# A change to a kernel

A Trainium2 kernel in raw Bass. Each change is traced through the code before it is run; then its result is given, and at the end why.

## The inputs

From the reference program:

~~~python
kernel_name = 'mk_recurrent_d4_jaxref_r8_51d1ce'
~~~

The reference program's inputs, by name, type and shape:

~~~text
L0_attn_x: float32 [16, 256, 128]
L0_attn_mask: bool [256, 256]
L0_attn_Wq: float32 [128, 128]
L0_attn_Wk: float32 [128, 128]
L0_attn_Wv: float32 [128, 128]
L0_attn_Wout: float32 [128, 128]
L0_ffn_Win: float32 [128, 64]
L0_ffn_bin_: float32 [64]
L0_ffn_W1: float32 [64, 16]
L0_ffn_b1: float32 [64, 16]
L0_ffn_W2: float32 [64, 16]
L0_ffn_b2: float32 [64]
L0_ffn_Wout: float32 [64, 128]
L0_ffn_bout: float32 [128]
L1_attn_W_q: float32 [128, 128]
L1_attn_b_q: float32 [128]
L1_attn_W_k: float32 [128, 128]
L1_attn_b_k: float32 [128]
L1_attn_W_v: float32 [128, 128]
L1_attn_b_v: float32 [128]
L1_attn_W_o: float32 [128, 128]
L1_attn_b_o: float32 [128]
L1_ffn_Ws: float32 [8, 128]
L1_ffn_bs: float32 [8]
L1_ffn_W1: float32 [8, 128, 128]
L1_ffn_b1: float32 [8, 128]
L1_ffn_W2: float32 [8, 128, 128]
L1_ffn_b2: float32 [8, 128]
L2_attn_ln_g: float32 [128]
L2_attn_ln_b: float32 [128]
L2_attn_W_in: float32 [128, 512]
L2_attn_conv_w: float32 [256, 1, 4]
L2_attn_conv_b: float32 [256]
L2_attn_W_xp: float32 [256, 40]
L2_attn_W_dt: float32 [8, 256]
L2_attn_dt_bias: float32 [256]
L2_attn_A_log: float32 [256, 16]
L2_attn_D_skip: float32 [256]
L2_attn_W_out: float32 [256, 128]
L2_ffn_Wr: float32 [128, 16]
L2_ffn_br: float32 [16]
L2_ffn_W1: float32 [16, 128, 512]
L2_ffn_b1: float32 [16, 512]
L2_ffn_W2: float32 [16, 512, 128]
L2_ffn_b2: float32 [16, 128]
L3_attn_Wq: float32 [128, 128]
L3_attn_bq: float32 [128]
L3_attn_Wk: float32 [128, 128]
L3_attn_bk: float32 [128]
L3_attn_Wv: float32 [128, 128]
L3_attn_bv: float32 [128]
L3_attn_Wg: float32 [128, 1]
L3_attn_bg: float32 [1]
L3_ffn_wqkv: float32 [2, 128, 1536]
L3_ffn_q_scale: float32 [2, 64]
L3_ffn_k_scale: float32 [2, 64]
L3_ffn_wo: float32 [2, 512, 128]
L3_ffn_ln_g: float32 [2, 128]
L3_ffn_ln_b: float32 [2, 128]
L3_ffn_w1: float32 [2, 128, 682]
L3_ffn_b1: float32 [2, 682]
L3_ffn_w2: float32 [2, 341, 128]
L3_ffn_b2: float32 [2, 128]
~~~

## The kernel

This version passes the check below. Parts that the changes do not touch are left out, as marked.

~~~python
import concourse.bass as bass
from concourse import mybir
from contextlib import ExitStack
from collections import namedtuple
import numpy as np
F32 = mybir.dt.float32
BF16 = mybir.dt.bfloat16
ALU = mybir.AluOpType
ACT = mybir.ActivationFunctionType
AX = mybir.AxisListType
D = 128
SEQ = 256
NB = 2
T = NB * SEQ
TT = T // 128
# ... lines 16 to 20 left out
DEPTH, LH, LD, WIN = 2, 8, 64, 64
# ... lines 22 to 27 left out
PEN_SCALE = 1.0e16
# ... lines 29 to 37 left out
CONSTS = [("ident", 128), ("mean", 128), ("ones", 128), ("before", 128), ("sumsel", 128), ("bd8", 128), ("bd64", 128),
          ("unpad", 4 * 128), ("decrow", SEQ), ("dectok", 2), ("rank8", E1), ("rank16", E2),
          ("dist", 2 * SEQ), ("qcos", SEQ), ("qsin", SEQ), ("kcos", SEQ), ("ksin", SEQ), ("rot", 128),
# ... lines 41 to 55 left out
class Link:
    def __init__(self, eng, sem):
        self.eng, self.sem, self.n = eng, sem, 0
    def __call__(self, ins):
        self.n += 1
        ins.then_inc(self.sem, 1)
        self.eng.wait_ge(self.sem, self.n)
        return ins
# ... lines 64 to 79 left out
LINKS = "act_link dve_link pool_link "
# ... lines 81 to 84 left out
def ln_scalar(nc, act, s, c, PB, link, n=0):
# ... lines 86 to 88 left out
    link(nc.scalar.activation(c.lnr[:], PB[:, 1, :], ACT.Ln, bias=c.eps))
    nc.scalar.activation(c.lnr[:], c.lnr[:], ACT.Exp, scale=-0.5).then_inc(s.ln_rstd, 1)
def ln_vector(nc, dve, s, c, src, dst, PB, link, n=0):
# ... lines 92 to 96 left out
    link(nc.vector.scalar_tensor_tensor(out=c.lnt[:], in0=PB[:, 1, :], scalar=c.eps, in1=c.lnt[:], op0=ALU.add, op1=ALU.mult))
    link(nc.vector.scalar_tensor_tensor(out=c.lnt[:], in0=c.lnt[:], scalar=-3.0, in1=c.lnr[:], op0=ALU.add, op1=ALU.mult))
# ... lines 99 to 101 left out
    link(nc.vector.scalar_tensor_tensor(out=tmp, in0=tmp, scalar=-2.0, in1=recip, op0=ALU.add, op1=ALU.mult))
    return nc.vector.scalar_tensor_tensor(out=dst, in0=num, scalar=-1.0, in1=tmp, op0=ALU.mult, op1=ALU.mult)
def gate_scalar(nc, act, s, c, link):
    link(nc.scalar.activation(c.ga[:], c.Y[:], ACT.Abs))
    link(nc.scalar.activation(c.ga[:], c.ga[:], ACT.Exp, scale=-1.0))
    nc.scalar.activation(c.ga[:], c.ga[:], ACT.Ln, bias=c.one).then_inc(s.gate_log, 1)
# ... lines 108 to 120 left out
UNITS = NH * NB
# ... lines 122 to 134 left out
def turned_on_scalar(m, masked):
    return masked or m % 2 == 1
# ... lines 137 to 139 left out
def att_tensor(nc, pe, s, c, w, b, PB, w_out, fill=None):
# ... lines 141 to 147 left out
        last = nc.tensor.matmul(PB[:, 0, t * 128:(t + 1) * 128], c.XN[:, t * 128:(t + 1) * 128], w.v,
                                start=True, stop=True)
# ... lines 150 to 153 left out
    for i in range(STEPS):
        if i < UNITS and i % 2 == 0:
            if i + 2 > SBANKS:
                pe.wait_ge(s.scores_read, i + 2 - SBANKS)
            for qt in range(2):
                for u in (i, i + 1):
                    g, sq, j = unit(u)
                    q0 = sq * SEQ + qt * 128
                    last = nc.tensor.matmul(PB[:, u % SBANKS, qt * SEQ:(qt + 1) * SEQ], b.QP[32 * j:32 * j + 32, g, q0:q0 + 128],
                                            b.KP[32 * j:32 * j + 32, g, sq * SEQ:(sq + 1) * SEQ], start=True, stop=True)
# ... lines 164 to 175 left out
        if 0 <= m < UNITS and m % 2 == 0:
# ... lines 177 to 180 left out
            for kt in range(2):
                for u in (m, m + 1):
                    g, sq, j = unit(u)
                    last = nc.tensor.matmul(PB[32 * j:32 * j + 32, 7, sq * SEQ:(sq + 1) * SEQ],
                                            b.VT[:, 2 * sq + kt, 4 * g + j, :], b.PT[:, u % BUFS, kt, :],
                                            start=kt == 0, stop=kt == 1, tile_position=(0, 32 * j))
            last.then_inc(s.ctx_ready, 2)
        g = group_at(i, LAG_D)
        if g is not None:
            pe.wait_ge(s.ctx_copied, g + 1)
            if g:
                pe.wait_ge(s.den_taken, g)
            nc.tensor.matmul(PB[:, 6, :], c.sumsel, b.OS[:, g % 2, :], start=True, stop=True).then_inc(s.den_ready, 1)
        if fill and i >= UNITS + LAG_T:
            fill(i - UNITS - LAG_T)
    if fill:
        for k in range(STEPS - UNITS - LAG_T, 9):
            fill(k)
    for g in range(NG):
        pe.wait_ge(s.ctx_scaled, g + 1)
        last = nc.tensor.matmul(PB[:, 0, :], w_out[:, g * 128:(g + 1) * 128], b.Z[:, g, :], start=g == 0, stop=g == NG - 1)
    last.then_inc(s.att_ready, 1)
def copy_queries(nc, act, s, b, PB, bias, masked):
    for g in range(NG):
        act.wait_ge(s.q_ready, g + 1)
        nc.scalar.activation(b.QP[:, g, :], PB[:, g, :], ACT.Identity, scale=float(DH) ** -0.5,
                             bias=bias[:, g:g + 1] if masked else 0.0).then_inc(s.q_copied, 1)
def att_scalar(nc, act, s, c, b, PB, link, masked, fill=None):
    for i in range(STEPS):
        m = i - LAG_P
        if 0 <= m < UNITS and turned_on_scalar(m, masked):
            act.wait_ge(s.probT_ready, m + 1)
            if m >= BUFS:
                act.wait_ge(s.ctx_ready, m - BUFS + 1)
            nc.scalar.activation(b.PT[:, m % BUFS].rearrange("p k q -> p (k q)"), PB[:, SBANKS + m % TBANKS, :],
                                 ACT.Copy).then_inc(turned_done(s, m)[0], 1)
        if i < UNITS:
            act.wait_ge(s.max_taken, i + 1)
            if i >= BUFS:
                act.wait_ge(s.probT_ready, i - BUFS + 1)
            for qt in range(2):
                src = b.TS[:, i % TBUFS, qt, :] if masked else PB[:, i % SBANKS, qt * SEQ:(qt + 1) * SEQ]
                last = nc.scalar.activation(b.PP[:, i % BUFS, qt, :], src, ACT.Exp, scale=-1.0, bias=b.MX[:, i % BUFS, qt:qt + 1])
            last.then_inc(s.exp_done, 1)
        g = group_at(i, LAG_O)
        if g is not None:
            act.wait_ge(s.ctx_ready, GU * (g + 1))
            if g >= 2:
                act.wait_ge(s.ctx_scaled, g - 1)
            nc.scalar.activation(b.OS[:, g % 2, :], PB[:, 7, :], ACT.Copy).then_inc(s.ctx_copied, 1)
        g = group_at(i, LAG_D)
        if g is not None:
            act.wait_ge(s.den_ready, g + 1)
            nc.scalar.activation(b.LG[:], PB[:, 6, :], ACT.Ln).then_inc(s.den_logged, 1)
            act.wait_ge(s.den_logged, g + 1)
            if g >= 2:
                act.wait_ge(s.ctx_scaled, g - 1)
            nc.scalar.activation(b.RG[:, g % 2, :], b.LG[:], ACT.Exp, scale=-1.0).then_inc(s.recip_ready, 1)
            act.wait_ge(s.recip_ready, g + 1)
        if fill and i >= UNITS + LAG_T:
            fill(i - UNITS - LAG_T)
    if fill:
        for k in range(STEPS - UNITS - LAG_T, 9):
            fill(k)
def copy_keys_values(nc, dve, s, w, b, PB, masked):
    for g in range(NG):
        dve.wait_ge(s.k_ready, g + 1)
        if masked:
            nc.vector.tensor_scalar(b.KP[:, g, :], PB[:, 4 + g, :], w.bk[:, g:g + 1], -1.0, ALU.add, ALU.mult).then_inc(s.k_copied, 1)
        else:
            nc.vector.tensor_scalar(b.KP[:, g, :], PB[:, 4 + g, :], -1.0, None, ALU.mult).then_inc(s.k_copied, 1)
    dve.wait_ge(s.zeroed, 1)
    dve.wait_ge(s.v_ready, 1)
    vt = b.VT[:].rearrange("p t h c -> p (t h) c")[:, :, 0:DH]
    vp = PB[:, 0, :].rearrange("p (a c) -> p a c", c=DH)
    if masked:
        for t in range(TT):
            last = nc.vector.tensor_tensor(b.VT[:, t, :, 0:DH], PB[:, 0, t * 128:(t + 1) * 128].rearrange("p (h c) -> p h c", c=DH),
                                           w.bv.rearrange("p (h c) -> p h c", c=DH), ALU.add)
        last.then_inc(s.v_copied, 1)
# ... lines 261 to 268 stand in the diff
            dve.wait_ge(s.probT_ready, m + 1)
            if m >= BUFS:
                dve.wait_ge(s.ctx_ready, m - BUFS + 1)
            nc.vector.tensor_copy(b.PT[:, m % BUFS].rearrange("p k q -> p (k q)"),
                                  PB[:, SBANKS + m % TBANKS, :]).then_inc(turned_done(s, m)[0], 1)
        if i < UNITS:
            g, sq, j = unit(i)
            dve.wait_ge(s.scores_ready, i + 1)
            src = PB[:, i % SBANKS, :].rearrange("p (t k) -> p t k", k=SEQ)
# ... lines 278 to 283 stand in the diff
                src = b.TS[:, i % TBUFS]
            nc.vector.tensor_reduce(b.MX[:, i % BUFS, :], src, AX.X, ALU.min).then_inc(s.max_taken, 1)
        g = group_at(i, LAG_D + 1)
        if g is not None:
            dve.wait_ge(s.recip_ready, g + 1)
            if g:
                dve.wait_ge(s.ctx_scaled, g)
            nc.vector.tensor_tensor(b.DT[:], PB[:, 6, :], b.RG[:, g % 2, :], ALU.mult).then_inc(s.den_taken, 1)
def att_gpsimd(nc, pool, s, b, link):
    link(nc.gpsimd.memset(b.VT[:], 0.0))
    nc.gpsimd.memset(b.VT[:, :, :, DH:DH + 1].rearrange("p t h c -> p (t h) c"), 1.0).then_inc(s.zeroed, 1)
    for g in range(NG):
        pool.wait_ge(s.den_taken, g + 1)
        link(nc.gpsimd.tensor_scalar(b.DT[:], b.DT[:], -1.0, 2.0, ALU.mult, ALU.add))
        link(nc.gpsimd.tensor_tensor(b.DT[:], b.DT[:], b.RG[:, g % 2, :], ALU.mult))
        nc.gpsimd.tensor_tensor(b.Z[:, g, :], b.OS[:, g % 2, :], b.DT[:], ALU.mult).then_inc(s.ctx_scaled, 1)
L0_SEMS = LN_SEMS + ATT_SEMS + GATE_SEMS + LINKS + "hid_ready hid_done ffn_ready y_ready "
def layer0(nc, c, w, PB):
    with ExitStack() as ctx:
        s = semaphores(nc, ctx, L0_SEMS)
        s = s._replace(scores_read=s.exp_done)
        b = att_buffers(nc, ctx, "l0", H=[2, T])
        with nc.Block() as block:
            @block.tensor
            def _(pe):
                ln_tensor(nc, pe, s, c, c.X[:], PB)
                def hidden_layer(i):
                    if i > 8:
                        return
                    if i < 8:
                        if i >= 2:
                            pe.wait_ge(s.hid_done, i - 1)
                        else:
                            pe.wait_ge(s.exp_done, UNITS)
                        nc.tensor.matmul(PB[:, 2 + i % 2, :], w.w1[:, i * 128:(i + 1) * 128], c.XN[:],
                                         start=True, stop=True).then_inc(s.hid_ready, 1)
                    if i:
                        pe.wait_ge(s.hid_done, i)
                        nc.tensor.matmul(PB[:, 1, :], w.w2[:, (i - 1) * 128:i * 128], b.H[:, (i - 1) % 2, :],
                                         start=i == 1, stop=i == 8).then_inc(s.ffn_ready, 1)
                att_tensor(nc, pe, s, c, w, b, PB, w.out, hidden_layer)
            @block.scalar
            def _(act):
                link = Link(act, s.act_link)
                act.preload_act_table_set(EXP_LN)
                ln_scalar(nc, act, s, c, PB, link)
                def hidden_layer(i):
                    if i < 8:
                        act.wait_ge(s.hid_ready, i + 1)
                        if i >= 2:
                            act.wait_ge(s.ffn_ready, i - 1)
                        nc.scalar.activation(b.H[:, i % 2, :], PB[:, 2 + i % 2, :], ACT.Relu, bias=w.b1c[:, i:i + 1]).then_inc(s.hid_done, 1)
                copy_queries(nc, act, s, b, PB, None, False)
                att_scalar(nc, act, s, c, b, PB, link, False, hidden_layer)
                act.wait_ge(s.y_ready, 1)
                gate_scalar(nc, act, s, c, link)
            @block.vector
            def _(dve):
                link = Link(dve, s.dve_link)
                ln_vector(nc, dve, s, c, c.X[:], c.XN[:], PB, link).then_inc(s.xn_ready, 1)
                copy_keys_values(nc, dve, s, w, b, PB, False)
                att_vector(nc, dve, s, c, b, PB, link, False)
                dve.wait_ge(s.att_ready, 1)
                dve.wait_ge(s.xn_ready, 1)
                link(nc.vector.tensor_tensor(c.S[:], PB[:, 0, :], c.XN[:], ALU.add))
                dve.wait_ge(s.ffn_ready, 8)
                nc.vector.tensor_scalar(c.Y[:], PB[:, 1, :], w.bout, None, ALU.add).then_inc(s.y_ready, 1)
                dve.wait_ge(s.y_ready, 1)
                gate_vector(nc, dve, s, c, link)
            @block.gpsimd
            def _(pool):
                att_gpsimd(nc, pool, s, b, Link(pool, s.pool_link))
        clear(nc, s)
L1_SEMS = (LN_SEMS + LINKS + "q_ready qf_relu qf_ready kv_ready kv_biased kf_ready kvsum_ready "
           "kvsum_masked num_ready den_ready recip_ready ctx_scaled att_ready att_done ones_set "
           "logits_ready logits_shifted route_exp pmax_ready route_ready pmaxT_ready routeT_ready xp_ready "
           "routeT_copied keep_ready hid_ready hid_done ffn_ready y_ready count_ready count_taken yT_ready saved ")
def layer1(nc, c, w, r, it, x_mid, s_mid, PB):
    with ExitStack() as ctx:
        s = semaphores(nc, ctx, L1_SEMS)
        b = buffers(nc, ctx, "l1", QF=[T], KV=[TT, 257], KM=[NB, 128], KS=[NB, 128], RG=[T], LG=[T], CT=[T], DN=[T],
                    LO=[TT, E1], EX=[TT, E1], OH=[TT, E1], WK=[TT, E1], M1=[TT], SM=[TT], PX=[TT, 128],
                    XP=[T], OT=[T], PEN=[T, BF16], H=[2, T])
        with nc.Block() as block:
            @block.tensor
            def _(pe):
                ln_tensor(nc, pe, s, c, c.X[:], PB)
                pe.wait_ge(s.xn_ready, 1)
                for t in range(TT):
                    last = nc.tensor.matmul(PB[:, 0, t * E1:(t + 1) * E1], c.XN[:, t * 128:(t + 1) * 128], w.s,
                                            start=True, stop=True)
                last.then_inc(s.logits_ready, 1)
                for t in range(TT):
                    last = nc.tensor.matmul(PB[:, 2 + t // 2, t % 2 * 256:t % 2 * 256 + 256],
                                            c.XN[:, t * 128:(t + 1) * 128], w.kv, start=True, stop=True)
                last.then_inc(s.kv_ready, 1)
                nc.tensor.matmul(PB[:, 1, :], w.q, c.XN[:], start=True, stop=True).then_inc(s.q_ready, 1)
                pe.wait_ge(s.kf_ready, 1)
                for sq in range(NB):
                    for t in range(2):
                        last = nc.tensor.matmul(PB[:, 4 + sq, 0:129], b.KV[:, 2 * sq + t, 0:128], b.KV[:, 2 * sq + t, 128:257],
                                                start=t == 0, stop=t == 1)
                last.then_inc(s.kvsum_ready, 1)
                pe.wait_ge(s.pmax_ready, 1)
                pe.wait_ge(s.route_ready, 1)
                for t in range(TT):
                    last = nc.tensor.transpose(PB[:, 0, t * 128:(t + 1) * 128], b.PX[:, t, :], c.ident)
                last.then_inc(s.pmaxT_ready, 1)
                for t in range(TT):
                    last = nc.tensor.transpose(PB[0:E1, 2, t * 128:(t + 1) * 128], b.OH[:, t, :], c.ident)
                last.then_inc(s.routeT_ready, 1)
                pe.wait_ge(s.qf_relu, 1)
                for t in range(TT):
                    o = PB[:, 1, t * E1:(t + 1) * E1]
                    nc.tensor.matmul(o, c.before, b.OH[:, t, :], start=True, stop=t == 0)
                    for u in range(t):
                        nc.tensor.matmul(o, c.ones, b.OH[:, u, :], start=False, stop=u == t - 1)
                for t in range(TT):
                    last = nc.tensor.matmul(PB[:, 1, TT * E1:TT * E1 + E1], c.ones, b.OH[:, t, :], start=t == 0, stop=t == TT - 1)
                last.then_inc(s.count_ready, 1)
                pe.wait_ge(s.kvsum_masked, 1)
                pe.wait_ge(s.qf_ready, 1)
                for sq in range(NB):
                    last = nc.tensor.matmul(PB[:, 6, sq * SEQ:(sq + 1) * SEQ], b.KM[:, sq, :], b.QF[:, sq * SEQ:(sq + 1) * SEQ],
                                            start=True, stop=True)
                last.then_inc(s.num_ready, 1)
                for sq in range(NB):
                    last = nc.tensor.matmul(PB[:, 7, sq * SEQ:(sq + 1) * SEQ], b.KS[:, sq, :], b.QF[:, sq * SEQ:(sq + 1) * SEQ],
                                            start=True, stop=True)
                last.then_inc(s.den_ready, 1)
                pe.wait_ge(s.xp_ready, 1)
                pe.wait_ge(s.keep_ready, 1)
                for e in range(E1 + 1):
                    if e < E1:
                        if e >= 2:
                            pe.wait_ge(s.hid_done, e - 1)
                        nc.tensor.matmul(PB[:, 4 + e % 2, :], w.w1[:, e * 128:(e + 1) * 128], b.XP[:], start=True, stop=False)
                        nc.tensor.matmul(PB[:, 4 + e % 2, :], c.identb[0:E1, e:e + 1].broadcast_to([E1, 128]), b.PEN[0:E1, :],
                                         start=False, stop=True).then_inc(s.hid_ready, 1)
                    if e:
                        pe.wait_ge(s.hid_done, e)
                        nc.tensor.matmul(PB[:, 3, :], w.w2[:, (e - 1) * 128:e * 128], b.H[:, (e - 1) % 2, :],
                                         start=e == 1, stop=False).then_inc(s.ffn_ready, 1)
                nc.tensor.matmul(PB[:, 3, :], w.b2[0:E1, :], b.OT[0:E1, :], start=False, stop=True).then_inc(s.ffn_ready, 1)
                pe.wait_ge(s.ctx_scaled, 1)
                pe.wait_ge(s.count_taken, 1)
                nc.tensor.matmul(PB[:, 1, :], w.o, b.CT[:], start=True, stop=True).then_inc(s.att_ready, 1)
                pe.wait_ge(s.y_ready, 1)
                for t in range(TT):
                    last = nc.tensor.transpose(PB[:, 0, t * 128:(t + 1) * 128], c.Y[:, t * 128:(t + 1) * 128], c.ident)
                last.then_inc(s.yT_ready, 1)
            @block.scalar
            def _(act):
                link = Link(act, s.act_link)
# ... lines 438 to 446 left out
                link(nc.scalar.activation(b.LG[:], PB[:, 7, :], ACT.Ln, bias=c.aeps))
                nc.scalar.activation(b.RG[:], b.LG[:], ACT.Exp, scale=-1.0).then_inc(s.recip_ready, 1)
# ... lines 449 to 454 left out
            def _(dve):
                link = Link(dve, s.dve_link)
# ... lines 457 to 482 left out
                for sq in range(NB):
                    nc.vector.tensor_tensor(b.KM[:, sq, :], PB[:, 4 + sq, 0:128], c.bd8, ALU.mult)
                    last = nc.vector.tensor_scalar(b.KS[:, sq, :], c.bd8, PB[:, 4 + sq, 128:129], None, ALU.mult)
# ... lines 486 to 514 left out
            def _(pool):
                nc.gpsimd.memset(b.KV[:, :, 256:257].rearrange("p t o -> p (t o)"), 1.0).then_inc(s.ones_set, 1)
                pool.wait_ge(s.qf_relu, 1)
                nc.gpsimd.tensor_tensor(b.QF[:].rearrange("p (s n) -> p s n", n=SEQ), b.QF[:].rearrange("p (s n) -> p s n", n=SEQ),
                                        c.decrow.unsqueeze(1).broadcast_to([128, NB, SEQ]), ALU.mult).then_inc(s.qf_ready, 1)
        clear(nc, s)
def place_tokens(nc, r, tiles, y_mid):
    with ExitStack() as ctx:
        s = semaphores(nc, ctx, "dve_link places_ready scattered")
        off = ctx.enter_context(nc.sbuf_tensor("off", [128, E1], F32))
        pos = ctx.enter_context(nc.sbuf_tensor("pos", [128, tiles], F32))
        idx = ctx.enter_context(nc.sbuf_tensor("idx", [128, tiles], mybir.dt.int32))
        with nc.Block() as block:
            @block.vector
            def _(dve):
                link = Link(dve, s.dve_link)
# ... lines 531 to 533 left out
                link(nc.vector.tensor_tensor(r.route[:], r.route[:], off[:].unsqueeze(1).broadcast_to([128, tiles, E1]), ALU.mult))
# ... lines 535 to 537 left out
            def _(pool):
                pool.wait_ge(s.places_ready, 1)
                for t in range(tiles):
                    pool.indirect_dma_start(out=y_mid, out_offset=bass.IndirectOffsetOnAxis(ap=idx[:, t:t + 1], axis=0),
                                            in_=r.y[:, t, :], in_offset=None).then_inc(s.scattered, 16)
                pool.wait_ge(s.scattered, 16 * tiles)
# ... lines 544 to 551 left out
def layer2(nc, c, w, wf, PB):
    with ExitStack() as ctx:
        s = semaphores(nc, ctx, L2_SEMS)
        b = buffers(nc, ctx, "l2", XM=[T], XI=[2, NB, TAPS - 1 + SEQ], XC=[2, T], ZS=[2, T], DL=[2, T], DU=[2, T],
# ... lines 556 to 559 left out
        def hid_wait(eng, k):
            if k % 2:
                eng.wait_ge(s.hid_odd, (k + 1) // 2)
            else:
                eng.wait_ge(s.hid_even, k // 2 + 1)
        with nc.Block() as block:
# ... lines 566 to 634 left out
            def _(act):
                link = Link(act, s.act_link)
# ... lines 637 to 653 left out
                nc.scalar.activation(b.EE[:], b.EE[:], ACT.Exp, scale=-1.0).then_inc(s.dt_exp, 1)
                act.preload_act_table_set(LN)
                act.wait_ge(s.dt_u, 1)
                nc.scalar.activation(b.DU[:], b.UU[:], ACT.Ln).then_inc(s.dt_log, 1)
# ... lines 658 to 670 left out
                for n in range(NS):
                    if n >= 2:
                        act.wait_ge(s.state_ready, n - 1)
                    for k in range(2):
                        last = nc.scalar.activation(b.DA[:, n % 2, k, :].rearrange("p (s t) -> p s t", t=SEQ)[:, :, 1:SEQ],
                                                    b.DL[:, k, :].rearrange("p (s t) -> p s t", t=SEQ)[:, :, 1:SEQ],
                                                    ACT.Exp, scale=c.aneg[:, k * NS + n:k * NS + n + 1])
# ... lines 678 to 690 left out
            def _(dve):
                link = Link(dve, s.dve_link)
# ... lines 693 to 743 left out
                nc.vector.tensor_scalar(b.UU[:], b.EE[:], 1.0, None, ALU.add).then_inc(s.dt_u, 1)
                dve.wait_ge(s.dt_u, 1)
                link(nc.vector.scalar_tensor_tensor(out=b.EE[:], in0=b.UU[:], scalar=-1.0, in1=b.EE[:], op0=ALU.add, op1=ALU.subtract))
                dve.wait_ge(s.dt_log, 1)
                link(nc.vector.tensor_tensor(b.EE[:], b.DU[:], b.EE[:], ALU.subtract))
                nc.vector.scalar_tensor_tensor(out=b.DL[:], in0=b.DL[:], scalar=0.0, in1=b.EE[:], op0=ALU.max,
                                               op1=ALU.add).then_inc(s.delta_ready, 1)
                dve.wait_ge(s.delta_ready, 1)
                dve.wait_ge(s.silu_x, 2)
                link(nc.vector.tensor_tensor(b.DU[:], b.DL[:], b.XC[:], ALU.mult))
                def hidden(k):
                    dve.wait_ge(s.hid_ready, k + 1)
                    if k >= 4:
                        dve.wait_ge(s.ffn_ready, k - 3)
                    nc.vector.tensor_scalar(b.H[:, k % 4, :], PB[:, HID_BANKS[k % 3], :], w.b1[:, k:k + 1], 0.0,
                                            ALU.add, ALU.max).then_inc(s.hid_odd, 1)
                def weigh(e):
                    dve.wait_ge(s.bank_done, e + 1)
                    dve.wait_ge(s.gateT_ready, e + 1)
                    nc.vector.tensor_tensor(b.YB[:, e % 2, :], b.YB[:, e % 2, :], PB[:, 6, :], ALU.mult).then_inc(s.weighted, 1)
                for n in range(NS):
                    dve.wait_ge(s.b_ready, n + 1)
                    nc.vector.tensor_tensor(b.DB[:, n % 2, :, :], b.DU[:], PB[:, 0, :].unsqueeze(1).broadcast_to([128, 2, T]),
                                            ALU.mult).then_inc(s.drive_ready, 1)
                    hidden(HTILES * n + 1)
                    dve.wait_ge(s.drive_ready, n + 1)
                    dve.wait_ge(s.decay_ready, n + 1)
                    if n >= 2:
                        dve.wait_ge(s.part_ready, n - 1)
                    nc.vector.tensor_tensor_scan(b.ST[:, n % 2].rearrange("p k t -> p (k t)"), b.DA[:, n % 2].rearrange("p k t -> p (k t)"),
                                                 b.DB[:, n % 2].rearrange("p k t -> p (k t)"), 0.0, ALU.mult, ALU.add).then_inc(s.state_ready, 1)
                    dve.wait_ge(s.state_ready, n + 1)
                    hidden(HTILES * n + 3)
                    if n:
                        weigh(n - 1)
                dve.wait_ge(s.y_summed, 1)
                for k in range(2):
                    last = nc.vector.scalar_tensor_tensor(out=b.YA[:, k, :], in0=b.XC[:, k, :], scalar=w.dskip[:, k:k + 1],
                                                          in1=b.YA[:, k, :], op0=ALU.mult, op1=ALU.add)
                link(last)
                nc.vector.tensor_tensor(b.EE[:], b.YA[:], b.ZS[:], ALU.mult).then_inc(s.y_gated, 1)
                weigh(E2 - 1)
                dve.wait_ge(s.mamba_ready, 1)
                link(nc.vector.tensor_tensor(c.S[:], PB[:, 0, :], c.XN[:], ALU.add))
                dve.wait_ge(s.acc_done, E2)
                gate_vector(nc, dve, s, c, link)
            @block.gpsimd
            def _(pool):
                link = Link(pool, s.pool_link)
                for k in range(2):
                    nc.gpsimd.memset(b.XI[:, k, :, 0:TAPS - 1], 0.0)
                last = nc.gpsimd.memset(b.DA[:].rearrange("p a k (s t) -> p (a k s) t", t=SEQ)[:, :, 0:1], 0.0)
                last.then_inc(s.pads_set, 1)
                def add_bank(e):
                    pool.wait_ge(s.weighted, e + 1)
                    if e == 0:
                        nc.gpsimd.tensor_copy(c.Y[:], b.YB[:, 0, :]).then_inc(s.acc_done, 1)
                    else:
                        nc.gpsimd.tensor_tensor(c.Y[:], c.Y[:], b.YB[:, e % 2, :], ALU.add).then_inc(s.acc_done, 1)
                    pool.wait_ge(s.acc_done, e + 1)
                pool.wait_ge(s.gates_ready, 1)
                for n in range(NS):
                    if n >= 2:
                        pool.wait_ge(s.gateT_ready, n - 1)
                    nc.gpsimd.tensor_copy(b.GS[:, n % 2], b.OA[:, :, n:n + 1].broadcast_to([128, TT, 128])).then_inc(s.gate_spread, 1)
                    pool.wait_ge(s.state_ready, n + 1)
                    pool.wait_ge(s.c_copied, n + 1)
                    cn = b.CN[:, n % 2, :].unsqueeze(1).broadcast_to([128, 2, T])
                    out = b.CH if n else b.YA
                    nc.gpsimd.tensor_tensor(out[:], b.ST[:, n % 2], cn, ALU.mult).then_inc(s.part_ready, 1)
                    pool.wait_ge(s.part_ready, n + 1)
                    if n:
                        last = nc.gpsimd.tensor_tensor(b.YA[:], b.YA[:], b.CH[:], ALU.add)
                        if n < NS - 1:
                            link(last)
                        else:
                            last.then_inc(s.y_summed, 1)
                        add_bank(n - 1)
# ... lines 822 to 834 stand in the diff
                ln_tensor(nc, pe, s, c, c.X[:], PB)
                pe.wait_ge(s.xn_ready, 1)
                nc.tensor.matmul(PB[:, 2, :], w.grow, c.XN[:], start=True, stop=True)
                for t in range(TT):
                    last = nc.tensor.matmul(PB[:, 3, t:t + 1], c.XN[:, t * 128:(t + 1) * 128], w.gcol, start=True, stop=True)
                last.then_inc(s.gate_ready, 1)
                pe.wait_ge(s.gate_raw, 1)
                att_tensor(nc, pe, s, c, w, b, PB, c.unpad)
            @block.scalar
            def _(act):
                link = Link(act, s.act_link)
                act.preload_act_table_set(EXP_LN)
                ln_scalar(nc, act, s, c, PB, link)
                act.wait_ge(s.gate_raw, 1)
                link(nc.scalar.activation(b.GU[:], b.GA[:], ACT.Abs))
                link(nc.scalar.activation(b.GU[:], b.GU[:], ACT.Exp, scale=-1.0))
                act.preload_act_table_set(LN)
                nc.scalar.activation(b.GU[:], b.GU[:], ACT.Ln, bias=c.one).then_inc(s.gate_exp, 1)
                act.preload_act_table_set(EXP_LN)
                act.wait_ge(s.gate_u, 1)
                link(nc.scalar.activation(b.GJ[:], b.GU[:, 0:T], ACT.Exp))
                nc.scalar.activation(b.GI[:], b.GU[:, T:T + TT], ACT.Exp).then_inc(s.gi_ready, 1)
                act.wait_ge(s.gi_ready, 1)
                link(nc.scalar.activation(b.PI[:], b.GI[:], ACT.Exp, scale=-float(np.log(SEQ - 2)), bias=c.pow))
# ... lines 859 to 866 stand in the diff
            def _(dve):
                link = Link(dve, s.dve_link)
                ln_vector(nc, dve, s, c, c.X[:], c.XN[:], PB, link).then_inc(s.xn_ready, 1)
                dve.wait_ge(s.gate_ready, 1)
                nc.vector.tensor_scalar(b.GA[:, 0:T], PB[:, 2, :], w.bg, None, ALU.add)
                nc.vector.tensor_scalar(b.GA[:, T:T + TT], PB[:, 3, 0:TT], w.bg, None, ALU.add).then_inc(s.gate_raw, 1)
                dve.wait_ge(s.gate_raw, 1)
                dve.wait_ge(s.gate_exp, 1)
                nc.vector.scalar_tensor_tensor(out=b.GU[:], in0=b.GA[:], scalar=0.0, in1=b.GU[:], op0=ALU.min,
                                               op1=ALU.subtract).then_inc(s.gate_u, 1)
                copy_keys_values(nc, dve, s, w, b, PB, True)
# ... lines 878 to 908 stand in the diff
            "probT_copied ctx_ready ctx_recip ctx_scaled o_ready x_added hn_ready gate_in_ready gelu_done val_ready hid_ready "
            "out_ready layer_done ")
NW = SEQ // WIN
NT = LI // 128
FT = [(0, 128), (128, 128), (256, HIDL - 256)]
def layer3_ffn(nc, c, ws, PB):
    with ExitStack() as ctx:
        s = semaphores(nc, ctx, L3F_SEMS)
        b = buffers(nc, ctx, "l3f", HS=[NB, SEQ], HN=[T], RW=[2, T], SQ=[2, T], C1=[2, T], C2=[2, T], NR=[2, T], RN=[2, T],
                    QK=[2 * NT, T], VL=[NB, 3, LI], MX=[NW], SH=[2, T], PP=[2, T], PT=[2, T], OF=[NT, T], LG=[T], DT=[T],
                    RG=[2, T], G=[3, T], HH=[3, T])
        F = c.XN
        U, A = 2 * NT, NT * NB
        with nc.Block() as block:
            @block.tensor
            def _(pe):
                for l in range(DEPTH):
                    w, u0, a0 = ws[l], l * U, l * A
                    pe.wait_ge(s.shift_done, 2 * l + 1)
                    hs = b.HS[:].rearrange("p s t -> p (s t)")
                    for u in range(U + 1):
                        if u < U:
                            if u >= 2:
                                pe.wait_ge(s.raw_copied, u0 + u - 1)
                            nc.tensor.matmul(PB[:, u % 2, :], w.qkv[:, u * 128:(u + 1) * 128], hs, start=True, stop=True).then_inc(s.raw_ready, 1)
                        if u < NB * 3:
                            sq, o = divmod(u, 3)
                            if u >= 2:
                                pe.wait_ge(s.v_copied, NB * 3 * l + u - 1)
                            t0 = sq * SEQ + o * WIN
                            nc.tensor.matmul(PB[:, 6 + u % 2, :], hs[:, t0:t0 + 128], w.qkv[:, 2 * LI:3 * LI], start=True, stop=True).then_inc(s.v_ready, 1)
                        if u:
                            v = u - 1
                            if v >= 2:
                                pe.wait_ge(s.norm_taken, u0 + v - 1)
                                pe.wait_ge(s.sin_done, u0 + v - 1)
                            pe.wait_ge(s.raw_copied, u0 + v + 1)
                            nc.tensor.matmul(PB[:, 4 + v % 2, :], c.rotq[l] if v < NT else c.rotk[l], b.RW[:, v % 2, :],
                                             start=True, stop=True).then_inc(s.rot_ready, 1)
                            pe.wait_ge(s.squared, u0 + v + 1)
                            nc.tensor.matmul(PB[:, 2 + v % 2, :], c.bd64, b.SQ[:, v % 2, :], start=True, stop=True).then_inc(s.norm_ready, 1)
                    pe.wait_ge(s.v_copied, NB * 3 * (l + 1))
                    pe.wait_ge(s.norm_taken, u0 + U)
                    pe.wait_ge(s.sin_done, u0 + U)
                    pe.wait_ge(s.qk_ready, u0 + U)
                    for m in range(A + 3):
                        if m < A:
                            hp, sq = divmod(m, NB)
                            if m >= 2:
                                pe.wait_ge(s.win_shifted, a0 + m - 1)
                            for win in range(NW):
                                q0 = sq * SEQ + win * WIN
                                k0 = q0 - WIN if win else q0
                                for h in range(2):
                                    r = slice(LD * h, LD * h + LD)
                                    last = nc.tensor.matmul(PB[r, m % 2, win * 128:win * 128 + 2 * WIN], b.QK[r, hp, q0:q0 + WIN],
                                                            b.QK[r, NT + hp, k0:k0 + 2 * WIN], start=win == 0, stop=False,
                                                            skip_group_check=True)
                            last = nc.tensor.matmul(PB[:, m % 2, :], c.identb, c.windowb, start=False, stop=True, skip_group_check=True)
                            last.then_inc(s.win_ready, 1)
                        v = m - 2
                        if 0 <= v < A:
                            pe.wait_ge(s.prob_ready, a0 + v + 1)
                            if v >= 2:
                                pe.wait_ge(s.probT_copied, a0 + v - 1)
                            for win in range(NW):
                                last = nc.tensor.transpose(PB[:, 2 + v % 2, win * 128:(win + 1) * 128],
                                                           b.PP[:, v % 2, win * 128:(win + 1) * 128], c.ident)
                            last.then_inc(s.probT_ready, 1)
                        v = m - 3
                        if 0 <= v < A:
                            hp, sq = divmod(v, NB)
                            if sq == 0 and hp >= 2:
                                pe.wait_ge(s.ctx_scaled, l * NT + hp - 1)
                            pe.wait_ge(s.probT_copied, a0 + v + 1)
                            k = 4 + 2 * (hp % 2)
                            for win in range(NW):
                                o0 = sq * SEQ + win * WIN
                                for h in range(2):
                                    r = slice(LD * h, LD * h + LD)
                                    p = b.PT[:, v % 2, win * 128 + h * WIN:win * 128 + h * WIN + WIN]
                                    f0 = (2 * hp + h) * LD
                                    nc.tensor.matmul(PB[r, k, o0:o0 + WIN], b.VL[:, sq, max(win - 1, 0), f0:f0 + LD], p,
# ... lines 992 to 1002 left out
                    for i, (f0, fn) in enumerate(FT):
                        nc.tensor.matmul(PB[0:fn, 2 + i, :], w.wg[:, f0:f0 + fn], b.HN[:], start=True, stop=True).then_inc(s.gate_in_ready, 1)
                        nc.tensor.matmul(PB[0:fn, 5 + i, :], w.wa[:, f0:f0 + fn], b.HN[:], start=True, stop=True).then_inc(s.val_ready, 1)
                    for i, (f0, fn) in enumerate(FT):
# ... lines 1007 to 1010 left out
            def _(act):
                link = Link(act, s.act_link)
                act.preload_act_table_set(EXP_LN)
                for l in range(DEPTH):
                    w, u0, a0 = ws[l], l * U, l * A
                    for u in range(U + 1):
# ... lines 1017 to 1023 left out
                        if u < NB * 3:
                            sq, o = divmod(u, 3)
                            act.wait_ge(s.v_ready, NB * 3 * l + u + 1)
                            nc.scalar.activation(b.VL[:, sq, o, :], PB[:, 6 + u % 2, :], ACT.Copy).then_inc(s.v_copied, 1)
                        if u:
                            v = u - 1
                            act.wait_ge(s.norm_guarded, u0 + v + 1)
                            link(nc.scalar.activation(b.NR[:, v % 2, :], b.NR[:, v % 2, :], ACT.Ln, scale=NORM_SCALE))
                            if v >= 2:
                                act.wait_ge(s.qk_ready, u0 + v - 1)
                            nc.scalar.activation(b.RN[:, v % 2, :], b.NR[:, v % 2, :], ACT.Exp, scale=-0.5, bias=c.lnnorm).then_inc(s.rnorm_ready, 1)
                    for m in range(A + 4):
                        if m < A:
# ... lines 1037 to 1039 left out
                            nc.scalar.activation(b.PP[:, m % 2, :], b.SH[:, m % 2, :], ACT.Exp, scale=8.0).then_inc(s.prob_ready, 1)
# ... lines 1041 to 1047 left out
                        if 0 <= v and v % NB == NB - 1:
                            hp = v // NB
                            act.wait_ge(s.ctx_ready, a0 + v + 1)
                            link(nc.scalar.activation(b.LG[:], PB[:, 5 + 2 * (hp % 2), :], ACT.Ln))
                            if l or hp >= 2:
                                act.wait_ge(s.ctx_scaled, l * NT + hp - 1)
                            nc.scalar.activation(b.RG[:, hp % 2, :], b.LG[:], ACT.Exp, scale=-1.0).then_inc(s.ctx_recip, 1)
                            act.wait_ge(s.ctx_recip, l * NT + hp + 1)
                    ln_scalar(nc, act, s, c, PB, link, l)
                    for i, (f0, fn) in enumerate(FT):
# ... lines 1058 to 1063 left out
            def _(dve):
                link = Link(dve, s.dve_link)
# ... lines 1066 to 1070 left out
                two = lambda x: x.unsqueeze(1).broadcast_to([128, NB, SEQ])
                for l in range(DEPTH):
# ... lines 1073 to 1075 left out
                    for u in range(U + 1):
                        seq = lambda x: x.rearrange("p (s t) -> p s t", t=SEQ)
                        if u < U:
# ... lines 1079 to 1093 left out
                            dve.sem_inc(s.norm_guarded, 1)
# ... lines 1095 to 1100 left out
                    for m in range(A + 5):
# ... lines 1102 to 1111 left out
                        if 0 <= v and v % NB == NB - 1:
                            hp = v // NB
# ... lines 1114 to 1123 left out
                    for i, (f0, fn) in enumerate(FT):
# ... lines 1125 to 1148 left out
def network(nc, x, consts, w0, w1, w2, w2f, w3, w3f, out, layers):
    tokens = x.shape[0]
    chunks = tokens // T
    with ExitStack() as ctx:
# ... lines 1153 to 1155 left out
        tiles = {n: sb(n, parts) for n, parts, _ in pieces}
        c = view(tiles["consts"], CONSTS)
        v0, v1, v2, v3 = view(tiles["w0s"], W0), view(tiles["w1s"], W1), view(tiles["w2s"], W2), view(tiles["w3s"], W3)
        per_layer = columns(W3F)[1] // DEPTH
        ws = [view(tiles["w3fs"][:, l * per_layer:(l + 1) * per_layer], W3F_LAYER) for l in range(DEPTH)]
# ... lines 1161 to 1168 left out
        with ExitStack() as pro:
            s = semaphores(nc, pro, "loaded exped folded fold_ready dve_link")
            with nc.Block() as block:
                @block.sync
                def _(sp):
                    for n, _, src in pieces:
                        sp.dma_start(tiles[n][:], src).then_inc(s.loaded, 16)
# ... lines 1176 to 1184 left out
                def _(dve):
                    link = Link(dve, s.dve_link)
# ... lines 1187 to 1238 left out
        with nc.Fori(0, chunks) as it:
            with ExitStack() as io:
                s = semaphores(nc, io, GATE_SEMS + "x_loaded s_loaded y_loaded yT_ready y_ready act_link dve_link ")
                with nc.Block() as block:
# ... lines 1243 to 1254 left out
                    def _(act):
                        act.preload_act_table_set(EXP_LN)
                        act.wait_ge(s.y_ready, 1)
                        gate_scalar(nc, act, s, c, Link(act, s.act_link))
                    @block.vector
                    def _(dve):
# ... lines 1261 to 1265 left out
                        gate_vector(nc, dve, s, c, Link(dve, s.dve_link))
# ... lines 1267 to 1290 left out
def constants():
# ... lines 1292 to 1312 left out
    k["dist"] = (2.0 - np.abs(q - np.arange(SEQ)[None, None, :])).reshape(128, 2 * SEQ)
# ... lines 1314 to 1319 left out
    scale = base[None, :] ** ((t - SEQ // 2) / f(WIN // 2))[:, None]
    rep = lambda a: np.tile(a.T, (4, 1))
    cos, sin = np.cos(fr), np.sin(fr)
    k["qcos"], k["qsin"], k["kcos"], k["ksin"] = rep(cos * scale), rep(sin * scale), rep(cos / scale), rep(sin / scale)
# ... lines 1324 to 1337 left out
    k["lnpen"] = one * -np.log(PEN_SCALE)
# ... lines 1339 to 1400 left out
~~~

## The check

Each version is built for the chip and then run in the instruction-level simulator with its race detector on. The run must end, and the outputs must be finite and agree with the reference within bounds. A version can fail by a data race, a semaphore race, a deadlock, NaN or inf, wrong values, a read of memory that it has not written, or a refusal by the build. The simulator fills memory that was never written with NaN and refuses most reads of bytes that still belong to an earlier tile. The race detector takes semaphore waits and drains, with what follows from them, as order. Queue order serves between TensorE's matmuls and transposes, except in the row-tile case below; on another engine it does not order a compute instruction's write after an earlier compute instruction's read, whatever the distance. It also counts as data races, when nothing orders them, two engines on one PSUM bank and 32-partition quadrant, reads included; two matmuls from different row tiles of one tiling mode into one bank and quadrant; and two Pool instructions in which different Q7 cores both read or both write the same 16 partitions, the cores being counted from each operand's start partition. A wait on an engine's compute instruction covers its earlier compute instructions. Most reads of SBUF or PSUM bytes last written under another tensor's name are refused, padding included.

## Change 1, to the kernel above

~~~diff
--- before.py
+++ after.py
@@ -261,8 +261,6 @@
     else:
         nc.vector.tensor_copy(vt, vp).then_inc(s.v_copied, 1)
 def att_vector(nc, dve, s, c, b, PB, link, masked):
-    if masked:
-        dve.wait_ge(s.logpen_ready, 1)
     for i in range(STEPS + 1):
         m = i - LAG_P
         if 0 <= m < UNITS and not turned_on_scalar(m, masked):
@@ -278,6 +276,8 @@
             if masked:
                 if i >= TBUFS:
                     dve.wait_ge(s.exp_done, i - TBUFS + 1)
+                if i in (0, 4):
+                    dve.wait_ge(s.logpen_ready, sq + 1)
                 nc.vector.scalar_tensor_tensor(out=b.TS[:, i % TBUFS], in0=src, scalar=LN_PEN_SCALE, in1=b.LP[:, 2 * sq:2 * sq + 2, :],
                                                op0=ALU.add, op1=ALU.subtract).then_inc(s.scores_masked, 1)
                 dve.wait_ge(s.scores_masked, i + 1)
@@ -822,13 +822,33 @@
                 add_bank(E2 - 1)
         clear(nc, s)
 L3_SEMS = (LN_SEMS + ATT_SEMS + LINKS + "logpen_ready gate_ready gate_raw gate_exp gate_u "
-           "gi_ready penq_ready ")
+           "gi_ready gates_derived pen_first pen_second ")
 def layer3_attention(nc, c, w, PB):
     with ExitStack() as ctx:
         s = semaphores(nc, ctx, L3_SEMS)
         s = s._replace(scores_read=s.scores_masked)
         b = att_buffers(nc, ctx, "l3", TS=[TBUFS, 2, SEQ], LP=[TT, SEQ], PQ=[TT, SEQ], T1=[TT, SEQ], T2=[TT, SEQ], GA=[T + TT],
                         GU=[T + TT], GJ=[T], NJ=[T], GI=[TT], AI=[TT], PI=[TT])
+        def penalties(eng, sq, link):
+            tiles = (2 * sq, 2 * sq + 1)
+            gates = slice(sq * SEQ, (sq + 1) * SEQ)
+            ai = lambda t: b.AI[:, t:t + 1]
+            for t in tiles:
+                eng.tensor_scalar(b.T2[:, t, :], b.GJ[:, gates], ai(t), 1.0, ALU.add, ALU.min)
+                last = eng.tensor_scalar(b.T1[:, t, :], b.NJ[:, gates], ai(t), 0.0, ALU.add, ALU.max)
+            link(last)
+            for t in tiles:
+                eng.tensor_scalar(b.T1[:, t, :], b.T1[:, t, :], ai(t), None, ALU.mult)
+                last = eng.tensor_scalar(b.T2[:, t, :], b.T2[:, t, :], b.GI[:, t:t + 1], None, ALU.mult)
+            link(last)
+            both = slice(2 * sq, 2 * sq + 2)
+            link(eng.tensor_tensor(b.T1[:, both], b.T1[:, both], b.T2[:, both], ALU.add))
+            for t in tiles:
+                last = eng.tensor_scalar(b.T2[:, t, :], c.dist[:, t % 2 * SEQ:(t % 2 + 1) * SEQ], b.PI[:, t:t + 1], 1.0, ALU.add, ALU.min)
+            link(last)
+            link(eng.tensor_scalar(b.T2[:, both], b.T2[:, both], 1e-32, None, ALU.max))
+            link(eng.tensor_tensor(b.T1[:, both], b.T1[:, both], b.T2[:, both], ALU.mult))
+            return eng.tensor_scalar(b.PQ[:, both], b.T1[:, both], 1e-32, None, ALU.max)
         with nc.Block() as block:
             @block.tensor
             def _(pe):
@@ -859,8 +879,9 @@
                 act.sem_inc(s.gi_ready, 1)
                 act.preload_act_table_set(LN)
                 copy_queries(nc, act, s, b, PB, c.bqs, True)
-                act.wait_ge(s.penq_ready, 1)
-                nc.scalar.activation(b.LP[:], b.PQ[:], ACT.Ln, scale=PEN_SCALE).then_inc(s.logpen_ready, 1)
+                for sq, ready in enumerate((s.pen_first, s.pen_second)):
+                    act.wait_ge(ready, 1)
+                    nc.scalar.activation(b.LP[:, 2 * sq:2 * sq + 2], b.PQ[:, 2 * sq:2 * sq + 2], ACT.Ln, scale=PEN_SCALE).then_inc(s.logpen_ready, 1)
                 act.preload_act_table_set(EXP_LN)
                 att_scalar(nc, act, s, c, b, PB, link, True)
             @block.vector
@@ -878,31 +899,17 @@
                 dve.wait_ge(s.gi_ready, 2)
                 link(nc.vector.tensor_scalar(b.NJ[:], b.GJ[:], -1.0, None, ALU.mult))
                 link(nc.vector.tensor_scalar(b.AI[:], b.GI[:], -1.0, 1.0, ALU.mult, ALU.add))
-                gates = lambda x, t: x[:, t // 2 * SEQ:(t // 2 + 1) * SEQ]
-                ai = lambda t: b.AI[:, t:t + 1]
-                for t in range(TT):
-                    nc.vector.tensor_scalar(b.T2[:, t, :], gates(b.GJ, t), ai(t), 1.0, ALU.add, ALU.min)
-                    last = nc.vector.tensor_scalar(b.T1[:, t, :], gates(b.NJ, t), ai(t), 0.0, ALU.add, ALU.max)
-                link(last)
-                for t in range(TT):
-                    last = nc.vector.tensor_scalar(b.T1[:, t, :], b.T1[:, t, :], ai(t), None, ALU.mult)
-                link(last)
-                for t in range(TT):
-                    last = nc.vector.scalar_tensor_tensor(out=b.T1[:, t, :], in0=b.T2[:, t, :], scalar=b.GI[:, t:t + 1], in1=b.T1[:, t, :],
-                                                          op0=ALU.mult, op1=ALU.add)
-                link(last)
-                for t in range(TT):
-                    last = nc.vector.tensor_scalar(b.T2[:, t, :], c.dist[:, t % 2 * SEQ:(t % 2 + 1) * SEQ], b.PI[:, t:t + 1], 1.0,
-                                                   ALU.add, ALU.min)
-                link(last)
-                link(nc.vector.scalar_tensor_tensor(out=b.T1[:], in0=b.T2[:], scalar=1e-32, in1=b.T1[:], op0=ALU.max, op1=ALU.mult))
-                nc.vector.tensor_scalar(b.PQ[:], b.T1[:], 1e-32, None, ALU.max).then_inc(s.penq_ready, 1)
+                dve.sem_inc(s.gates_derived, 1)
+                penalties(nc.vector, 0, link).then_inc(s.pen_first, 1)
                 att_vector(nc, dve, s, c, b, PB, link, True)
                 dve.wait_ge(s.att_ready, 1)
                 link(nc.vector.tensor_copy(c.S[:], PB[:, 0, :]))
             @block.gpsimd
             def _(pool):
-                att_gpsimd(nc, pool, s, b, Link(pool, s.pool_link))
+                link = Link(pool, s.pool_link)
+                pool.wait_ge(s.gates_derived, 1)
+                penalties(nc.gpsimd, 1, link).then_inc(s.pen_second, 1)
+                att_gpsimd(nc, pool, s, b, link)
         clear(nc, s)
 L3F_SEMS = (LN_SEMS + GATE_SEMS + LINKS + "pad_set shift_done raw_ready raw_copied squared norm_ready norm_taken norm_guarded rot_ready "
             "cos_done sin_done rnorm_ready rot_summed qk_ready v_ready v_copied win_ready win_shifted prob_ready probT_ready "
~~~

### Trace

1. The hunks, in order.
 - `att_vector`: the up-front `dve.wait_ge(s.logpen_ready, 1)` goes. Inside the loop, at i in (0, 4), it becomes `dve.wait_ge(s.logpen_ready, sq + 1)`, ahead of the read of `b.LP`.
 - `L3_SEMS`: `penq_ready` goes; `gates_derived`, `pen_first` and `pen_second` come in.
 - `penalties(eng, sq, link)` is new. It writes halves of `b.T1`, `b.T2` and `b.PQ`, and reads `b.GJ`, `b.NJ`, `b.AI`, `b.GI`, `b.PI` and `c.dist`.
 - Scalar block: one `Ln` over `b.LP` becomes two, each after its own semaphore, each raising `logpen_ready`.
 - Vector block: the inline penalty code becomes `dve.sem_inc(s.gates_derived, 1)` and `penalties(nc.vector, 0, link)`.
 - Gpsimd block: `pool.wait_ge(s.gates_derived, 1)` and `penalties(nc.gpsimd, 1, link)` now stand before `att_gpsimd`.

2. Footprints of the two halves. For sq=0, `tiles` is (0, 1), `gates` is 0:256 and `both` is 0:2. For sq=1 they are (2, 3), 256:512 and 2:4. The old code took gates at `t // 2 * SEQ`, so t=2,3 used 256:512 as well. The dist slice `t % 2 * SEQ` is unchanged. T1, T2 and PQ are written in disjoint columns by the two engines. GJ, NJ, AI, GI and PI are only read there. No overlap arises between the halves.

3. Arithmetic of the new chain. Old: T1 = max(NJ+ai, 0)*ai, then T1 = T2*GI + T1. New: T1 is multiplied by ai, T2 by GI, then both are added. Old: T1 = max(T2, 1e-32)*T1, then max with 1e-32. New: T2 is maxed first, the product follows, and PQ is the max. The values are the same apart from possible rounding. Each dependent stage has a `link` between it and the one before. In the first stage the two tiles' writes go to different slices; `last` covers the earlier ones, since a wait on an engine's compute instruction covers its earlier compute instructions. The overwrite of T2 by the dist stage follows the linked add that read it.

4. Operands on the gpsimd queue. All of them are SBUF tensors: the `att_buffers` names, AI/GI/PI columns as [128, 1] scalars, and `c.dist`. None is PSUM, which the Trainium skill bars from GpSimd. The passing code already issues `nc.gpsimd.tensor_scalar` with two operations and `tensor_tensor` with `ALU.mult`. For min and max with a pointer scalar on Pool, the Trainium skill does not say anything against them. Each op reads the partitions it writes, so each Q7 core keeps to its own 16.

5. Does the Pool half see finished inputs? `dve.sem_inc(s.gates_derived, 1)` is a sequencer instruction, and the Trainium skill's PSUM page warns that a trailing sequencer increment is not a completion signal. Here NJ and AI are each wrapped in `link`, which waits for the completion count before the sequencer goes on. GJ, GI and PI are behind `dve.wait_ge(s.gi_ready, 2)`, whose increments come from the `Exp` into GI and from `act.sem_inc(s.gi_ready, 1)` after the linked PI op. The increment is therefore sound once it executes.

6. Can it execute? The vector block in program order is: `ln_vector`, `wait gate_ready 1`, GA writes, `wait gate_raw 1`, `wait gate_exp 1`, GU with `gate_u`, then `copy_keys_values(nc, dve, s, w, b, PB, True)`, then `dve.wait_ge(s.gi_ready, 2)`, the NJ and AI links, and only then `dve.sem_inc(s.gates_derived, 1)`. What does `copy_keys_values` wait for? It waits on `k_ready` for each g, then, outside any condition on `masked`, on
 `dve.wait_ge(s.zeroed, 1)`
 followed by `dve.wait_ge(s.v_ready, 1)`.

7. Who raises `zeroed`? The printed increment is in `att_gpsimd`: `link(nc.gpsimd.memset(b.VT[:], 0.0))`, then the memset of the ones column with `.then_inc(s.zeroed, 1)`. Before the change `att_gpsimd` was the first thing in layer 3's gpsimd block, so `zeroed` went to 1 with no wait on any other engine. Now the Pool queue is: wait gates_derived >= 1, penalties, `pen_second`, memset VT, memset ones (`zeroed` = 1).

8. Values by hand. At entry both semaphores are 0. Pool issues its first instruction, the wait on `gates_derived` >= 1, and stops with the semaphore at 0. DVE passes the layer norm and the gate stages, since Scalar supplies `gate_exp` without needing Pool. It then negates the keys as `k_ready` rises and reaches `wait_ge(s.zeroed, 1)` with `zeroed` = 0. `gates_derived` is raised only beyond that point. DVE waits on Pool and Pool waits on DVE.

9. Could another engine break the ring? `gates_derived` is named in one increment, on the vector queue. The sixteen-odd lines of `att_tensor` left out belong to the tensor queue, and no printed line gives either of the two semaphores another source. The semaphores are layer 3's own set, allocated by `semaphores(nc, ctx, L3_SEMS)` and cleared at the end, and layers 0 to 2 leave nothing in them by any printed line. Scalar also stops: it waits `pen_first` >= 1, which DVE never issues. The ring depends on no timing; every schedule meets it on the first chunk.

10. Remaining places. In layer 3's scalar block the LP tiles: the first `Ln` writes 0:2 and raises `logpen_ready` to 1, the second writes 2:4 and raises it to 2. Both come from one queue in order, so a wait for `sq + 1` is well formed. It covers every unit only if units 0..3 are sq 0 and 4..7 are sq 1; the body of `unit` is left out. `pool_link` is shared through one `Link` object, so its count continues into `att_gpsimd` correctly. The net semaphore growth is two. The old LP is private to the layer. None of these is reached before step 8.

11. Weighing. A wrong unit mapping or a Pool operand refusal is only possible, with no printed line in support. The ring between `zeroed` and `gates_derived` is certain: Pool's memset of VT was moved behind a signal that the vector queue sends only after waiting for that memset. The forecast is a hang in layer 3 attention, with the tensor and scalar queues stalling behind it.

Verdict before the run: it deadlocks (chance of passing: 2 in 100).

### Result

The version deadlocked.

~~~text
DeadlockException: Deadlock detected!
simulate(): machine quiescent with 63 timeline(s) still parked — deadlock:
  core 0 I-3015: parked on SemWait { wait: SyncWait { sync_type: semaphore, id: 141, ant_name: Some("v_copied"), wait_mode: sem_ge_imm, wait_value: Some(1), wait_reg: None }, receive_overhead_ns: 29 }
  core 0 I-3436: parked on SemWait { wait: SyncWait { sync_type: semaphore, id: 113, ant_name: Some("pen_first"), wait_mode: sem_ge_imm, wait_value: Some(1), wait_reg: None }, receive_overhead_ns: 8 }
[cut]
~~~

## Trying a fix

Step 8 found this ring. I-3436 is Scalar's wait for `pen_first` 1; I-3015 waits for `v_copied` 1, which DVE raises only past `zeroed`. The list is cut there. Pool must raise `zeroed` before it waits for `gates_derived`, so the penalties belong between `att_gpsimd`'s memsets and its loop.

~~~diff
--- before.py
+++ after.py
@@ -290,7 +290,9 @@
                 dve.wait_ge(s.ctx_scaled, g)
             nc.vector.tensor_tensor(b.DT[:], PB[:, 6, :], b.RG[:, g % 2, :], ALU.mult).then_inc(s.den_taken, 1)
-def att_gpsimd(nc, pool, s, b, link):
+def att_gpsimd(nc, pool, s, b, link, after_zeroed=None):
     link(nc.gpsimd.memset(b.VT[:], 0.0))
     nc.gpsimd.memset(b.VT[:, :, :, DH:DH + 1].rearrange("p t h c -> p (t h) c"), 1.0).then_inc(s.zeroed, 1)
+    if after_zeroed:
+        after_zeroed()
     for g in range(NG):
         pool.wait_ge(s.den_taken, g + 1)
@@ -908,7 +910,8 @@
             def _(pool):
                 link = Link(pool, s.pool_link)
-                pool.wait_ge(s.gates_derived, 1)
-                penalties(nc.gpsimd, 1, link).then_inc(s.pen_second, 1)
-                att_gpsimd(nc, pool, s, b, link)
+                def second_half():
+                    pool.wait_ge(s.gates_derived, 1)
+                    penalties(nc.gpsimd, 1, link).then_inc(s.pen_second, 1)
+                att_gpsimd(nc, pool, s, b, link, second_half)
         clear(nc, s)
 L3F_SEMS = (LN_SEMS + GATE_SEMS + LINKS + "pad_set shift_done raw_ready raw_copied squared norm_ready norm_taken norm_guarded rot_ready "
~~~

Pool now raises `zeroed` with no wait on DVE, so DVE can reach `gates_derived` and both halves of the penalty can finish. `VT` shares no buffer with the penalties, and the one `Link` keeps its count. What remains is what the hang hid: whether units 0 to 3 are sequence 0 and 4 to 7 sequence 1, and whether Pool's `tensor_scalar` with a pointer scalar behaves like DVE's. The use of 0 and 4 in the change speaks for the first. Chance of passing: 86 in 100.

The patched version stopped with an error in the simulator.

~~~text
RuntimeError: Attempt to update semaphore #191 x_stored but it's being used by a software dma
~~~

### A second try, on top of the first

The ring is gone; a second fault that it hid now shows. The message gives `x_stored`, #191, a number that a software DMA holds. The only printed Pool DMA is `indirect_dma_start` in `place_tokens`, on `scattered`, so a likely clash is with that number. `L3_SEMS` lost one name and gained three, two more in all. If allocation hands out numbers in turn and reuses freed ones, as it likely does, those two shift the later sets. The chip has 256 semaphores. A repair has to restore the old count. `gi_ready` can take DVE's increment to 3 for Pool, and `gate_u` its increment to 2 for Scalar. Pool's finish needs its own name, unordered against DVE's, and takes `penq_ready`'s place.

~~~diff
--- before.py
+++ after.py
@@ -825,5 +825,5 @@
         clear(nc, s)
 L3_SEMS = (LN_SEMS + ATT_SEMS + LINKS + "logpen_ready gate_ready gate_raw gate_exp gate_u "
-           "gi_ready gates_derived pen_first pen_second ")
+           "gi_ready pen_second ")
 def layer3_attention(nc, c, w, PB):
     with ExitStack() as ctx:
@@ -882,6 +882,6 @@
                 act.preload_act_table_set(LN)
                 copy_queries(nc, act, s, b, PB, c.bqs, True)
-                for sq, ready in enumerate((s.pen_first, s.pen_second)):
-                    act.wait_ge(ready, 1)
+                for sq, (ready, count) in enumerate(((s.gate_u, 2), (s.pen_second, 1))):
+                    act.wait_ge(ready, count)
                     nc.scalar.activation(b.LP[:, 2 * sq:2 * sq + 2], b.PQ[:, 2 * sq:2 * sq + 2], ACT.Ln, scale=PEN_SCALE).then_inc(s.logpen_ready, 1)
                 act.preload_act_table_set(EXP_LN)
@@ -902,6 +902,6 @@
                 link(nc.vector.tensor_scalar(b.NJ[:], b.GJ[:], -1.0, None, ALU.mult))
                 link(nc.vector.tensor_scalar(b.AI[:], b.GI[:], -1.0, 1.0, ALU.mult, ALU.add))
-                dve.sem_inc(s.gates_derived, 1)
-                penalties(nc.vector, 0, link).then_inc(s.pen_first, 1)
+                dve.sem_inc(s.gi_ready, 1)
+                penalties(nc.vector, 0, link).then_inc(s.gate_u, 1)
                 att_vector(nc, dve, s, c, b, PB, link, True)
                 dve.wait_ge(s.att_ready, 1)
@@ -911,5 +911,5 @@
                 link = Link(pool, s.pool_link)
                 def second_half():
-                    pool.wait_ge(s.gates_derived, 1)
+                    pool.wait_ge(s.gi_ready, 3)
                     penalties(nc.gpsimd, 1, link).then_inc(s.pen_second, 1)
                 att_gpsimd(nc, pool, s, b, link, second_half)
~~~

The set has its old length and order, so every other semaphore should keep the number it had in the passing version. DVE's increment of `gi_ready` follows its own wait for 2, and its second one of `gate_u` follows Scalar's wait for 1 through `gi_ready`, so no earlier wait can count them by mistake. The risk is that the message has a different source, or that a later fault, in the unit order or in Pool's arithmetic, is still hidden. Chance of passing: 87 in 100.

The patched version passed the check.

The run confirms both patches together: `zeroed` comes before Pool's wait, and the old semaphore count gives a pass; nothing was run on a chip. The ring is cured and both penalty halves keep their engines. The first forecast's "What remains" was too short, since numbering also remained. The second cause guessed at left-out allocation; no run shows which semaphore clashed. Another count could bring it back, so allocation is another place to mend, and "has to restore the old count" was too strict. The figure of 256 semaphores in the second try is for each NeuronCore, not for the chip.

## Why change 1 failed

Each engine runs its own instruction stream and passes its waits in program order. Before the change the memsets of `b.VT` stood first in layer 3's gpsimd block, so `zeroed` needed no other engine and the vector queue could wait for it early. The change put Pool's wait for `gates_derived` ahead of them, and the vector queue raises `gates_derived` only after its wait for `zeroed`.

A chip would hang too: the Trainium skill's page on debugging hangs names an unsatisfiable set of semaphore waits as a cause.

The hang hid a second fault. Its rule comes from the simulator: while a semaphore number is, as the message puts it, "being used by a software dma", an update such as `x_stored`'s is refused. The change had made layer 3's set two names longer. With the length and order of the passing kernel restored, by further counts of `gi_ready` and `gate_u`, the error was gone. The runs therefore point to the length of the set, but how numbers are handed out is not shown and remains an inference.

The trace in hindsight. The forecast of a deadlock was right, and by the real cause. Steps 6 to 8 decided it, setting the `zeroed` wait against the place of `gates_derived`. Step 9 is false in a count: "sixteen-odd lines of `att_tensor` left out" should be 27 (7 + 4 + 12 + 4). The finding does not rest on it.

Step 10 counted "The net semaphore growth is two" and drew nothing from it, yet the first try stopped on a semaphore number. The same step left the unit mapping open. The patched version keeps the waits for `sq + 1` and passed, which bears the mapping out for this check. Step 4 left Pool's min and max with a pointer scalar without a positive source; the patched version runs them on Pool, and its outputs agreed with the reference within bounds.

To carry over. When work that waits on another engine is put at the head of a queue, list every signal the displaced instructions raise. Then check whether the awaited engine needs one of them, itself or through another engine, before it sends its own signal. Treat a change in the number of semaphores as a change to be traced as well, since it may renumber those allocated later.
